# A change to a kernel

A Trainium2 kernel in raw Bass. Each change is traced through the code before it is run; then its result is given, and at the end why.

## The inputs

From the reference program:

~~~python
kernel_name = 'mk_hybrid_d1_jaxref_r8_83f3b5'
~~~

The reference program's inputs, by name, type and shape:

~~~text
L0_attn_a_x: float32 [4, 1024, 128]
L0_attn_a_W_qkv: float32 [384, 128]
L0_attn_a_b_qkv: float32 [384]
L0_attn_a_W_out: float32 [128, 128]
L0_attn_a_b_out: float32 [128]
L0_attn_b_w_qkvff: float32 [640, 128]
L0_attn_b_w_gated: float32 [128, 128]
L0_attn_b_b_gated: float32 [128]
L0_attn_b_w_proj: float32 [128, 128]
L0_attn_b_b_proj: float32 [128]
L0_attn_b_gn_w: float32 [128]
L0_attn_b_gn_b: float32 [128]
L0_attn_b_w_ff: float32 [128, 256]
L0_attn_b_rms_w: float32 [128]
L0_ffn_router_w: float32 [128, 8]
L0_ffn_w1: float32 [8, 128, 512]
L0_ffn_b1: float32 [8, 512]
L0_ffn_w2: float32 [8, 512, 128]
L0_ffn_b2: float32 [8, 128]
L0_ffn_sw1: float32 [128, 512]
L0_ffn_sb1: float32 [512]
L0_ffn_sw2: float32 [512, 128]
L0_ffn_sb2: float32 [128]
~~~

## The kernel

This version passes the check below. Parts that the changes do not touch are left out, as marked.

~~~python
from contextlib import ExitStack
import concourse.bass as bass
from concourse import mybir
F32 = mybir.dt.float32
BF16 = mybir.dt.bfloat16
ALU = mybir.AluOpType
ACT = mybir.ActivationFunctionType
AX = mybir.AxisListType
P = 128
D = 128
BATCH, SEQ = 4, 1024
TOKENS = BATCH * SEQ
TILES = TOKENS // P
CH = 512
CT = CH // P
# ... lines 16 to 19 left out
JH = 4
GROUPS = BATCH * HEADS // JH
QROWS = 6 * HD
AROWS = QROWS + 3
KT = SEQ // P
VW = 32
U32 = mybir.dt.uint32
EXPERTS = 8
# ... lines 28 to 30 left out
SLOTS = EXPERTS * CAP
# ... lines 32 to 36 left out
RL = 128
GN_EPS = 1e-5
class Count:
    def __init__(self, eng, sem, turn=0, each=0):
        self.eng, self.sem, self.turn, self.each, self.n = eng, sem, turn, each, 0
    def mark(self, ins, by=1):
        ins.then_inc(self.sem, by)
        self.n += by
    def settle(self, eng=None):
        (eng or self.eng).wait_ge(self.sem, self.turn * self.each + self.n)
class Buffers:
    pass
def ring(stack, make, name, n, shape, dt):
    return [stack.enter_context(make(f"{name}{i}", shape, dt)) for i in range(n)]
def load_stage(nc, T, I, S):
    with ExitStack() as st:
        loaded = st.enter_context(nc.semaphore("ld_loaded"))
        weights = st.enter_context(nc.semaphore("ld_weights"))
        blank = st.enter_context(nc.semaphore("ld_blank"))
        zeroed = st.enter_context(nc.semaphore("ld_zeroed"))
        block = st.enter_context(nc.Block())
        xt = I["x"].rearrange("b (t p) d -> p (b t) d", p=P)
        @block.sync
        def _(sp):
            for c in range(CHUNKS):
                sp.dma_start(T.X[:, CT * c:CT * (c + 1), :], xt[:, CT * c:CT * (c + 1), :]).then_inc(loaded, 16)
# ... lines 63 to 65 left out
            sp.dma_start(T.sb2[:, :], I["b2"][EXPERTS, :].partition_broadcast(P)).then_inc(loaded, 16)
            sp.dma_start(T.places[:, :], I["places"]).then_inc(loaded, 16)
            sp.wait_ge(zeroed, 1)
            for e in range(EXPERTS + 1):
                sp.dma_start(S.xe[e * CAP:(e + 1) * CAP, :].rearrange("(p t) d -> p (t d)", p=P),
                             T.spare[0][:, 0:CAP // P * D]).then_inc(T.filled, 16)
            sp.dma_start(S.eo[SLOTS:SLOTS + P, :], T.spare[0][:, 0:D]).then_inc(T.filled, 16)
            sp.wait_ge(loaded, 16 * (CHUNKS + 5))
        @block.scalar
        def _(act):
            act.dma_start(T.sw1[:, :], I["w1"][EXPERTS, :, :]).then_inc(weights, 16)
            act.dma_start(T.sw2[:, :, :], I["w2"][EXPERTS, :, :].rearrange("(c p) h -> p c h", p=P)).then_inc(weights, 16)
            act.dma_start(T.rw[:, :], I["rw"]).then_inc(weights, 16)
            act.dma_start(T.sb1[:, :], I["b1"][EXPERTS, :, :]).then_inc(weights, 16)
            act.wait_ge(weights, 16 * 4)
        @block.vector
        def _(dve):
            dve.memset(T.spare[0][:, :], 0.0).then_inc(zeroed, 1)
        @block.gpsimd
        def _(pool):
            pool.memset(T.ident[:, :], 0.0).then_inc(blank, 1)
            pool.memset(T.ones[:, :], 1.0)
            pool.wait_ge(blank, 1)
            pool.affine_select(out=T.ident[:, :], in_=T.ident[:, :], compare_op=ALU.not_equal, fill=1.0,
                               base=0, pattern=[[-1, P]], channel_multiplier=1).then_inc(blank, 1)
def norm_stage(nc, T, tag, turn=True):
    with ExitStack() as st:
        sem = lambda n: st.enter_context(nc.semaphore(f"{tag}_{n}"))
        spread, root, xh_ready, turned, copied = map(
            sem, ("spread", "root", "xh_ready", "turned", "copied"))
        pst = ring(st, nc.psum_tensor, f"{tag}_ps", 2, [P, CH], F32)
        bn = st.enter_context(nc.sbuf_tensor(f"{tag}_bn", [P, TILES, 6], F32))
        block = st.enter_context(nc.Block())
        @block.vector
        def _(dve):
            with dve.Fori(0, TILES // CT) as i:
                t = i * CT
                for k in range(CT):
                    nc.vector.bn_stats(bn[:, bass.ds(t + k, 1), :].rearrange("p t s -> p (t s)"),
                                       T.X[:, bass.ds(t + k, 1), :].rearrange("p t d -> p (t d)")).then_inc(spread, 1)
# ... lines 106 to 130 left out
            with dve.Fori(0, CHUNKS // 2) as i:
                for a in range(2):
                    for k in range(CT):
                        t = i * (2 * CT) + (a * CT + k)
                        ins = nc.vector.tensor_scalar(T.XH[:, bass.ds(t, 1), :].rearrange("p t d -> p (t d)"), T.X[:, bass.ds(t, 1), :].rearrange("p t d -> p (t d)"),
                                                      T.mv[:, bass.ds(t, 1), 0:1].rearrange("p t s -> p (t s)"),
                                                      T.rs[:, bass.ds(t, 1)], ALU.subtract, ALU.mult)
                    ins.then_inc(xh_ready, 1)
        @block.tensor
        def _(pe):
            if not turn:
                return
            for c in range(CHUNKS):
                pe.wait_ge(xh_ready, c + 1)
                pe.wait_ge(copied, c + 1)
                for k in range(CT):
                    ins = nc.tensor.transpose(pst[c % 2][:, k * P:(k + 1) * P], T.XH[:, c * CT + k, :], T.ident[:, :])
                ins.then_inc(turned, 1)
        @block.scalar
        def _(act):
            act.sem_inc(copied, 2)
# ... lines 152 to 157 left out
            with act.Fori(0, CHUNKS // 2) as i:
                for a in range(2):
                    act.wait_ge(turned, 2 * i + a + 1)
                    nc.scalar.copy(T.XT[:, bass.ds(i * (2 * CH) + a * CH, CH)], pst[a][:, :]).then_inc(copied, 1)
def qkv_stage(nc, T, I, S):
    with ExitStack() as st:
        sem = lambda n: st.enter_context(nc.semaphore(f"qkv_{n}"))
        weights, projected, evacuated, vturned, vkept, split, cleared = map(
            sem, ("weights", "projected", "evacuated", "vturned", "vkept", "split", "cleared"))
        stored = [sem("stored0"), sem("stored1")]
        chain = sem("chain")
        wqkv = st.enter_context(nc.sbuf_tensor("qkv_w", [P, 3, D], F32))
        bqkv = st.enter_context(nc.sbuf_tensor("qkv_b", [P, 3], F32))
        zero = st.enter_context(nc.sbuf_tensor("qkv_zero", [QROWS, 8, SEQ], BF16))
        QK = ring(st, nc.sbuf_tensor, "qkv_qk", 2, [P, 2, CH], F32)
        R = ring(st, nc.sbuf_tensor, "qkv_r", 2, [P, 2, CH], F32)
        VT = ring(st, nc.sbuf_tensor, "qkv_vt", 2, [P, CH], F32)
        part = ring(st, nc.sbuf_tensor, "qkv_part", 2, [P, 3, 2, CH], BF16)
        ps = [ring(st, nc.psum_tensor, f"qkv_ps{w}", 2, [P, CH], F32) for w in range(3)]
        pvt = ring(st, nc.psum_tensor, "qkv_pvt", 2, [P, CH], F32)
        block = st.enter_context(nc.Block())
# ... lines 179 to 182 left out
        def _(sp):
            sp.dma_start(wqkv[:, :, :], I["w_qkv"]).then_inc(weights, 16)
            sp.dma_start(bqkv[:, :], I["b_qkv"]).then_inc(weights, 16)
            for a in range(2):
                sp.sem_inc(stored[a], 16)
            with sp.Fori(0, BATCH) as b:
                for a in range(2):
                    sp.wait_ge(split, 2 * b + a + 1)
                    for r in range(6):
                        for s, w, n in ((sq, 0, QP[r]), (sk, 1, KP[r])):
                            sp.dma_start(s[bass.ds(b * HEADS, HEADS), r, :, a * CH:(a + 1) * CH],
                                         part[a][:, n, w, :]).then_inc(stored[a], 16)
            sp.wait_ge(cleared, 1)
            for s in (S.q, S.k):
                sp.dma_start(s[GROUPS:GROUPS + 2, :, :, :].rearrange("g j r t -> r (g j) t"), zero[:, :, :]).then_inc(weights, 16)
            sp.wait_ge(weights, 64)
            for a in range(2):
                sp.wait_ge(stored[a], BATCH * 12 * 16 + 16)
        @block.tensor
        def _(pe):
            pe.wait_ge(weights, 32)
            with pe.Fori(0, BATCH) as b:
                for a in range(2):
                    c = 2 * b + a
                    pe.wait_ge(evacuated, 3 * c + 3)
                    for w in (2, 0, 1):
                        nc.tensor.matmul(ps[w][a][:, :], wqkv[:, w, :], T.XT[:, bass.ds(b * SEQ + a * CH, CH)],
                                         start=True, stop=True).then_inc(projected, 1)
                    pe.wait_ge(evacuated, 3 * c + 7)
                    pe.wait_ge(vkept, c + 1)
                    for k in range(CT):
                        ins = nc.tensor.transpose(pvt[a][:, k * P:(k + 1) * P], VT[a][:, k * P:(k + 1) * P], T.ident[:, :])
                    ins.then_inc(vturned, 1)
        @block.scalar
        def _(act):
            act.sem_inc(evacuated, 6)
            act.sem_inc(vkept, 2)
            act.wait_ge(weights, 32)
            with act.Fori(0, BATCH) as b:
                for a in range(2):
                    c = 2 * b + a
                    act.wait_ge(projected, 3 * c + 1)
                    nc.scalar.activation(VT[a][:, :], ps[2][a][:, :], ACT.Identity, bias=bqkv[:, 2:3]).then_inc(evacuated, 1)
                    act.wait_ge(chain, 6 * b + 3 * a + 2)
                    for w in range(2):
                        act.wait_ge(projected, 3 * c + 2 + w)
                        nc.scalar.activation(QK[a][:, w, :], ps[w][a][:, :], ACT.Identity,
                                             bias=bqkv[:, w:w + 1]).then_inc(evacuated, 1)
                    act.wait_ge(vturned, c + 1)
                    nc.scalar.copy(T.V[:, bass.ds(b * 4, 4), CT * a:CT * (a + 1), :],
                                   pvt[a][:, :].rearrange("p (t g e) -> p g t e", t=CT, g=4)).then_inc(vkept, 1)
        @block.vector
        def _(dve):
            dve.sem_inc(chain, 6)
            with dve.Fori(0, BATCH) as b:
                link = Count(dve, chain, b, 6)
                link.n = 6
                for a in range(2):
                    dve.wait_ge(evacuated, 6 * b + 3 * a + 9)
                    dve.wait_ge(stored[a], 12 * 16 * b + 16)
                    q, r, p = QK[a][:, :, :], R[a][:, :, :], part[a]
                    link.mark(nc.vector.tensor_copy(p[:, 0, :, :], q))
                    link.settle()
                    link.mark(nc.vector.tensor_tensor(r, q, p[:, 0, :, :], ALU.subtract))
                    link.settle()
                    link.mark(nc.vector.tensor_copy(p[:, 1, :, :], r))
                    link.settle()
                    nc.vector.tensor_tensor(p[:, 2, :, :], r, p[:, 1, :, :], ALU.subtract).then_inc(split, 1)
        @block.gpsimd
        def _(pool):
            pool.memset(zero[:, :, :], 0.0).then_inc(cleared, 1)
            pool.memset(T.V[:, GROUPS, :, :], 0.0)
            with pool.Fori(0, TILES // CT) as i:
                xs = T.X[:, bass.ds(i * CT, CT), :]
                pool.tensor_tensor(xs, xs, T.bo[:, :].unsqueeze(1).to_broadcast([P, CT, D]), ALU.add)
def attention_stage(nc, T, S):
    STEPS = 16
    EXPS = 2 * STEPS
    HIGHS = JH * KT * 2
    HALF = HIGHS // 2
# ... lines 263 to 271 stand in the diff
        o_stored = [sem("o_stored0"), sem("o_stored1")]
        free = T.XT[:, :].bitcast(BF16)
        hq = [free[:, e * JH * SEQ:(e + 1) * JH * SEQ].rearrange("p (j t) -> p j t", j=JH) for e in range(2)]
        hk = ring(st, nc.sbuf_tensor, "at_hk", 2, [P, 2, SEQ], BF16)
        eq = ring(st, nc.sbuf_tensor, "at_eq", 2, [P, JH, SEQ], BF16)
        ek = ring(st, nc.sbuf_tensor, "at_ek", 2, [P, 2, SEQ], BF16)
        prob = ring(st, nc.sbuf_tensor, "at_prob", 2, [P, JH, 2, CH], F32)
        prob += [T.spare[e][:, :].rearrange("p (j k q) -> p j k q", j=JH, k=2) for e in range(2)]
        vst = ring(st, nc.sbuf_tensor, "at_v", 2, [P, KT, JH, VW], F32)
        osb = ring(st, nc.sbuf_tensor, "at_o", 2, [P, CH], F32)
        hmax = ring(st, nc.sbuf_tensor, "at_hmax", 2, [P, JH * KT, 2], F32)
        low = ring(st, nc.sbuf_tensor, "at_low", 2, [P, JH * KT], F32)
# ... lines 284 to 292 stand in the diff
        @block.sync
        def _(sp):
            def load_high(g, e):
                for s, d in ((S.q, hq[e]), (S.k, hk[e])):
                    for h in range(2):
                        sp.dma_start(d[64 * h:64 * h + QROWS, h:JH:2, :] if d is hq[e] else d[64 * h:64 * h + QROWS, :, :],
                                     s[bass.ds(g, 1), h:JH:2, 0:QROWS, :].rearrange("g j r t -> (g r) j t")
                                     ).then_inc(high_loaded[e], 16)
            def load_group(g, e):
                for s, d in ((S.q, eq[e]), (S.k, ek[e])):
                    for h in range(2):
                        sp.dma_start(d[64 * h:64 * h + QROWS, h:JH:2, :] if d is eq[e] else d[64 * h:64 * h + QROWS, :, :],
                                     s[bass.ds(g, 1), h:JH:2, 0:QROWS, :].rearrange("g j r t -> (g r) j t")
                                     ).then_inc(loaded[e], 16)
            def load_rows(g, e, nth):
                sp.wait_ge(low_split, nth)
                for j in range(JH):
                    sp.dma_start(S.low[bass.ds(g, 1), j, :, :].rearrange("g r (t c) -> (g t) r c", c=P),
                                 lparts[e][KT * j:KT * (j + 1), :, :]).then_inc(rows_stored, 16)
                sp.wait_ge(rows_stored, nth * JH * 16)
                for h in range(2):
                    sp.dma_start(eq[e][64 * h + QROWS:64 * h + AROWS, h:JH:2, :],
                                 S.low[bass.ds(g, 1), h:JH:2, :, :].rearrange("g j r t -> (g r) j t")
                                 ).then_inc(rows_loaded[e], 16)
            def store_o(g, qc):
                for j in range(JH):
                    sp.dma_start(S.o[bass.ds(g, 1), j, :, qc * CH:(qc + 1) * CH].rearrange("g r t -> (g r) t"),
# ... lines 320 to 336 stand in the diff
                    sp.wait_ge(o_kept, 2 * g + 3)
                    store_o(g, 1)
                    load_rows(g + 1, 1 - a, g + 2)
                    sp.wait_ge(o_kept, 2 * g + 4)
                    store_o(g + 1, 0)
            sp.wait_ge(o_kept, 2 * GROUPS + 3)
            store_o(GROUPS, 1)
            for qc in range(2):
                sp.wait_ge(o_stored[qc], JH * 16 * (GROUPS + qc) + 16)
            for e in range(2):
                sp.wait_ge(high_loaded[e], 64 * (GROUPS // 2 + 1))
                sp.wait_ge(loaded[e], 64 * (GROUPS // 2 + 1 - e))
                sp.wait_ge(rows_loaded[e], 32 * (GROUPS // 2 + 1 - e))
# ... lines 350 to 370 stand in the diff
                for a in range(2):
                    g = g0 + a
                    pool.wait_ge(multiplied, 4 + 16 * g + 3)
# ... lines 374 to 390 stand in the diff
                                       eq[e][:, 2 * jp + i, qc * CH:(qc + 1) * CH], start=True, stop=True)
# ... lines 392 to 426 stand in the diff
                            pe.wait_ge(rows_loaded[e], g0 * 16 + 32)
                        if n == STEPS // 2:
                            pe.wait_ge(high_loaded[e], g0 * 32 + 128)
                        for i in range(2):
# ... lines 431 to 452 stand in the diff
                multiply(1, c, k)
        @block.scalar
        def _(act):
            act.sem_inc(exped, 2)
            act.sem_inc(o_kept, 2)
# ... lines 458 to 465 stand in the diff
                    g = g0 + a
                    for n in range(STEPS):
                        c = n // 2
                        if n % 2 == 0:
                            act.wait_ge(multiplied, 16 * g + 2 * c + 1)
                        for i in range(2):
# ... lines 472 to 497 stand in the diff
                nc.vector.tensor_copy(lparts[e][:, 0, :], bank).then_inc(chain, 1)
                dve.wait_ge(chain, links + 1)
                nc.vector.tensor_tensor(rest[e][:, :], bank, lparts[e][:, 0, :], ALU.subtract).then_inc(chain, 1)
                dve.wait_ge(chain, links + 2)
                nc.vector.tensor_copy(lparts[e][:, 1, :], rest[e][:, :]).then_inc(chain, 1)
# ... lines 503 to 517 stand in the diff
                    g, e = g0 + a, a
# ... lines 519 to 525 stand in the diff
def output_stage(nc, T, I, S):
    with ExitStack() as st:
        sem = lambda n: st.enter_context(nc.semaphore(f"out_{n}"))
        weights, inverted, divided, projected, added = map(
            sem, ("weights", "inverted", "divided", "projected", "added"))
        loaded = [sem("loaded0"), sem("loaded1")]
        wo = st.enter_context(nc.sbuf_tensor("out_w", [P, D], F32))
        OT = ring(st, nc.sbuf_tensor, "out_o", 2, [P, CH], F32)
        DN = ring(st, nc.sbuf_tensor, "out_dn", 2, [P, CH], F32)
        ps = ring(st, nc.psum_tensor, "out_ps", 2, [P, CH], F32)
        block = st.enter_context(nc.Block())
        so = S.o.rearrange("g j r t -> (g j) r t")
        @block.sync
        def _(sp):
            sp.dma_start(wo[:, :], I["w_out"]).then_inc(weights, 16)
            sp.wait_ge(weights, 16)
            with sp.Fori(0, BATCH) as b:
                for a in range(2):
                    sp.wait_ge(added, 2 * b + a + 1)
                    heads = so[bass.ds(b * HEADS + JH, HEADS), :, a * CH:(a + 1) * CH]
                    sp.dma_start(OT[a][:, :], heads[:, 0:HD, :]).then_inc(loaded[a], 16)
                    for r in range(HD):
                        sp.dma_start(DN[a][r:P:HD, :], heads[:, HD, :]).then_inc(loaded[a], 16)
        @block.vector
        def _(dve):
            dve.sem_inc(added, 2)
            with dve.Fori(0, BATCH) as b:
                for a in range(2):
                    c = 2 * b + a
                    dve.wait_ge(loaded[a], b * (16 * (HD + 1)) + 16 * (HD + 1))
                    nc.vector.reciprocal(DN[a][:, :], DN[a][:, :]).then_inc(inverted, 1)
                    dve.wait_ge(inverted, c + 1)
                    nc.vector.tensor_tensor(OT[a][:, :], OT[a][:, :], DN[a][:, :], ALU.mult).then_inc(divided, 1)
                    dve.wait_ge(projected, c + 1)
                    xs = T.X[:, bass.ds(c * CT, CT), :]
                    nc.vector.tensor_tensor(xs, ps[a][:, :].rearrange("p (t d) -> p t d", d=D), xs, ALU.add).then_inc(added, 1)
        @block.tensor
        def _(pe):
            pe.wait_ge(weights, 16)
            with pe.Fori(0, BATCH) as b:
                for a in range(2):
                    c = 2 * b + a
                    pe.wait_ge(divided, c + 1)
                    for k in range(CT):
                        ins = nc.tensor.matmul(ps[a][:, k * D:(k + 1) * D], OT[a][:, k * P:(k + 1) * P], wo[:, :],
                                               start=(k == 0), stop=(k == CT - 1), skip_group_check=True)
                    ins.then_inc(projected, 1)
def gate_stage(nc, T, I, S):
    N, E = TILES, EXPERTS
    with ExitStack() as st:
        gate_no[0] += 1
        tag = f"gate{gate_no[0]}"
        sem = lambda n: st.enter_context(nc.semaphore(f"{tag}_{n}"))
        logged, copied, turned, shifted, exped, masked, placed, chain = map(
            sem, ("logged", "copied", "turned", "shifted", "exped", "masked", "placed", "chain"))
        sb = lambda n, shape: st.enter_context(nc.sbuf_tensor(f"{tag}_{n}", shape, F32))
        LG = sb("lg", [E, TOKENS])
        L, G, K2, EQ = (sb(n, [P, N, E]) for n in ("l", "g", "k2", "eq"))
        M = sb("m", [P, N, 2, E])
        KEEP = sb("keep", [P, N, 2, E])
        A, B, POS = (sb(n, [P, N, 2, E]) for n in ("a", "b", "pos"))
        top, tot, den = sb("top", [P, N]), sb("tot", [P, N]), sb("den", [P, N])
        cnt = sb("cnt", [P, E])
        place = sb("place", [P, N, 2])
        psl = ring(st, nc.psum_tensor, f"{tag}_psl", 4, [P, CH], F32)
        pst, psa, psb = (st.enter_context(nc.psum_tensor(f"{tag}_{n}", [P, CH], F32)) for n in ("pst", "psa", "psb"))
        block = st.enter_context(nc.Block())
        @block.tensor
        def _(pe):
            for c in range(CHUNKS):
                if c >= 4:
                    pe.wait_ge(copied, c - 3)
                nc.tensor.matmul(psl[c % 4][0:E, :], T.rw[:, :], T.XT[:, c * CH:(c + 1) * CH],
                                 start=True, stop=True).then_inc(logged, 1)
            pe.wait_ge(copied, CHUNKS)
            for t in range(N):
                ins = nc.tensor.transpose(pst[:, t * E:(t + 1) * E], LG[:, t * P:(t + 1) * P], T.ident[0:E, 0:E])
            ins.then_inc(turned, 1)
            pe.wait_ge(masked, 1)
            m = M[:, :, :, :].rearrange("p t k e -> p (t k e)")
# ... lines 606 to 608 left out
        def _(act):
            for c in range(CHUNKS):
                act.wait_ge(logged, c + 1)
                nc.scalar.copy(LG[:, c * CH:(c + 1) * CH], psl[c % 4][0:E, :]).then_inc(copied, 1)
# ... lines 613 to 615 left out
        def _(dve):
            link = Count(dve, chain)
            wide = lambda a: a.unsqueeze(2).to_broadcast([P, N, E])
            rank = T.rank[:, :].unsqueeze(1).to_broadcast([P, N, E])
            def step(ins):
                link.mark(ins)
                link.settle()
            def first_best(out, key, best):
                step(nc.vector.tensor_tensor(EQ[:, :, :], key, wide(best), ALU.is_equal))
                step(nc.vector.tensor_tensor(EQ[:, :, :], EQ[:, :, :], rank, ALU.mult))
                step(nc.vector.tensor_reduce(top[:, :], EQ[:, :, :], AX.X, ALU.max))
# ... lines 627 to 629 left out
            step(nc.vector.tensor_reduce(top[:, :], lg, AX.X, ALU.max))
# ... lines 631 to 637 left out
            step(nc.vector.tensor_reduce(den[:, :], K2[:, :, :], AX.X, ALU.max))
# ... lines 639 to 641 left out
            step(nc.vector.tensor_reduce(tot[:, :], G[:, :, :], AX.X, ALU.add))
# ... lines 643 to 663 left out
            step(nc.vector.tensor_reduce(T.weight[:, :, :].rearrange("p t k -> p (t k)"), flat(A), AX.X, ALU.add))
# ... lines 665 to 670 left out
            step(nc.vector.tensor_reduce(place[:, :, :].rearrange("p t k -> p (t k)"), flat(POS), AX.X, ALU.add))
# ... lines 672 to 674 left out
def experts_stage(nc, T, I, S, tag):
    ROUTED = 2 * len(PARTS)
    TURNS = EXPERTS // 2
    WEIGHTS = 4
    RING = 2 * BATCH_ROWS
    with ExitStack() as st:
        sem = lambda n: st.enter_context(nc.semaphore(f"{tag}_{n}"))
        first, silued, second, kept, turned, x_turned, shared_done, added = map(
            sem, ("first", "silued", "second", "kept", "turned", "x_turned", "shared_done", "added"))
        wloaded = [sem("wloaded0"), sem("wloaded1")]
        xloaded = [sem(f"xloaded{r}") for r in range(3)]
        stored = [sem("stored0"), sem("stored1")]
# ... lines 687 to 696 left out
        ps1 = ring(st, nc.psum_tensor, f"{tag}_ps1", 4, [P, CH], F32)
        ps2 = ring(st, nc.psum_tensor, f"{tag}_ps2", 2, [P, CH], F32)
        pt = ring(st, nc.psum_tensor, f"{tag}_pt", 2, [P, CH], F32)
        block = st.enter_context(nc.Block())
# ... lines 701 to 737 left out
        def _(pe):
# ... lines 739 to 742 left out
            def down(c, k, w, tiles):
                pe.wait_ge(kept, c + 1)
                for f in range(FT):
                    pe.wait_ge(silued, c * FT + FT + f + 1)
                    for t in range(tiles):
                        ins = nc.tensor.matmul(ps2[k][:, t * D:(t + 1) * D], hid[k][:, f, t * P:(t + 1) * P], w(f),
                                               start=(f == 0 and t == 0), stop=(f == FT - 1 and t == tiles - 1),
                                               skip_group_check=True)
                ins.then_inc(second, 1)
            def turn(i, n):
# ... lines 753 to 756 left out
                for t in range(tiles):
                    ins = nc.tensor.transpose(pt[m % 2][:, t * P:(t + 1) * P], xin[m % 3][:, t, :], T.ident[:, :])
                ins.then_inc(turned, 1)
# ... lines 760 to 781 left out
        def _(act):
# ... lines 783 to 787 left out
            act.sem_inc(silued, FT)
            act.sem_inc(second, 2)
# ... lines 790 to 799 left out
        def _(dve):
            dve.sem_inc(kept, 2)
            dve.sem_inc(x_turned, 2)
            with dve.Fori(0, CHUNKS // 2) as i:
                for a in range(2):
# ... lines 805 to 811 left out
                    xs = T.X[:, bass.ds(i * (2 * CT) + a * CT, CT), :]
# ... lines 813 to 835 left out
            for g in range(2 * TILES):
# ... lines 837 to 840 left out
                xs = T.X[:, g // 2, :]
# ... lines 842 to 857 left out
def retention_stage(nc, T, I):
    NT = SEQ // RL
    HT = NT // 2
    TURNS = 4 + 3 * NT + 2
    WIDES = 6 + NT
    with ExitStack() as st:
        sem = lambda n: st.enter_context(nc.semaphore(f"rt_{n}"))
        (x_ready, turned, t_kept, projected, q_read, v_kept, decayed_qk, scored, masked, y_done, y_read,
         outered, m_free, wide, wide_kept, var_ready, rooted, yn_ready, gated, x_plus, chain, blank) = map(sem, (
             "x_ready", "turned", "t_kept", "projected", "q_read", "v_kept", "decayed_qk", "scored", "masked",
             "y_done", "y_read", "outered", "m_free", "wide", "wide_kept", "var_ready", "rooted", "yn_ready",
             "gated", "x_plus", "chain", "blank"))
        rotated = sem("rotated")
        loaded = sem("loaded")
        sb = lambda n, shape: st.enter_context(nc.sbuf_tensor(f"rt_{n}", shape, F32))
# ... lines 873 to 877 left out
        XH, XR = sb("xh", [P, NT, D]), sb("xr", [P, NT, D])
# ... lines 879 to 883 left out
        VS = ring(st, nc.sbuf_tensor, "rt_vs", 4, [P, HEADS, 32], F32)
        QT = [T.XT[:, e * 4 * CH:(e + 1) * 4 * CH].rearrange("p (i j t) -> p i j t", i=4, j=4) for e in range(2)]
        KTr = ring(st, nc.sbuf_tensor, "rt_kt", 2, [P, 4, RL], F32)
        QDT = ring(st, nc.sbuf_tensor, "rt_qdt", 3, [P, RL], F32)
        YP = sb("yp", [P, 4, RL])
        pick = T.ident[:, :].rearrange("p (j e) -> p j e", e=32)[:, :, 0:HD]
# ... lines 890 to 892 left out
        YT, GY = sb("yt", [P, CH]), sb("gy", [P, CH])
        mu, var = sb("mu", [P, HT * HEADS]), sb("var", [P, HT * HEADS])
        pt = ring(st, nc.psum_tensor, "rt_pt", 2, [P, CH], F32)
        pss = ring(st, nc.psum_tensor, "rt_ps", 2, [P, CH], F32)
        pq, py, pw, pm = (st.enter_context(nc.psum_tensor(f"rt_{n}", [P, CH], F32)) for n in ("pq", "py", "pw", "pm"))
        block = st.enter_context(nc.Block())
# ... lines 899 to 914 left out
        def _(pe):
            pe.wait_ge(loaded, 16 * LOADS)
            with pe.Fori(0, BATCH) as b:
                uses = [0]
                def turn_into(rows, src):
                    n = uses[0]
                    pe.wait_ge(t_kept, b * TURNS + n + 1)
                    for k, piece in enumerate(src):
                        ins = nc.tensor.transpose(pt[n % 2][0:rows, k * P:(k + 1) * P], piece, T.ident[:, :])
                    ins.then_inc(turned, 1)
                    uses[0] += 1
# ... lines 926 to 943 left out
                def values(k):
                    pe.wait_ge(wide_kept, b * WIDES + use_of_values(k) + 1)
                    pe.wait_ge(v_kept, b * NT + k + 2)
                    for i in range(4):
                        pe.wait_ge(masked, (b * NT + k) * 4 + i + 3)
                        for j in range(4):
                            ins = nc.tensor.matmul(pw[32 * j:32 * (j + 1), i * RL:(i + 1) * RL], VS[k % 4][:, 4 * i + j, :],
                                                   SM[k % 2][:, i, j, :], start=True, stop=True,
                                                   tile_position=(0, 32 * j), skip_group_check=True)
                    ins.then_inc(wide, 1)
                def gather(k):
# ... lines 955 to 962 left out
                    for i in range(4):
                        ins = nc.tensor.matmul(py[:, o + i * 32:o + (i + 1) * 32], YP[:, i, :], pick,
                                               start=(k == 0 and i == 0), stop=(i == 3), skip_group_check=True)
                    ins.then_inc(y_done, 1)
# ... lines 967 to 975 left out
                def finish(half):
# ... lines 977 to 979 left out
                    for k in range(HT):
# ... lines 981 to 984 left out
                        ins = nc.tensor.matmul(out, GY[:, k * P:(k + 1) * P], wp[:, :], start=False, stop=(k == HT - 1),
                                               skip_group_check=True)
                    ins.then_inc(outered, 1)
# ... lines 988 to 1023 left out
                assert uses[0] == TURNS
        @block.scalar
        def _(act):
            act.sem_inc(t_kept, 2)
            act.sem_inc(v_kept, 1)
            act.sem_inc(wide_kept, 1)
            act.wait_ge(loaded, 16 * LOADS)
            with act.Fori(0, BATCH) as b:
                uses = [0]
                def keep(out, cols=CH, **how):
                    n = uses[0]
                    act.wait_ge(turned, b * TURNS + n + 1)
                    nc.scalar.activation(out, pt[n % 2][:, 0:cols], ACT.Identity, **how).then_inc(t_kept, 1)
                    uses[0] += 1
                def keep_v(k):
                    act.wait_ge(q_read, b * NT + k + 2)
                    nc.scalar.copy(VS[k % 4][:, :, 0:HD], pq[:, 2 * D:3 * D].rearrange("p (h e) -> p h e", e=HD)
                                   ).then_inc(v_kept, 1)
                def keep_qk(k):
                    n = uses[0]
                    act.wait_ge(turned, b * TURNS + n + 1)
                    for j in range(4):
                        rows = slice(32 * j, 32 * (j + 1))
                        ins = nc.scalar.copy(QT[k % 2][rows, :, j, :], pt[n % 2][rows, :].rearrange("p (i t) -> p i t", t=RL))
                    ins.then_inc(t_kept, 1)
                    uses[0] += 1
                    keep(KTr[k % 2][:, :, :].rearrange("p i t -> p (i t)"))
                    keep(QDT[k % 3][:, :], RL)
                def keep_values(k):
                    act.wait_ge(wide, b * WIDES + use_of_values(k) + 1)
                    nc.scalar.copy(YP[:, :, :].rearrange("p i t -> p (i t)"), pw[:, :]).then_inc(wide_kept, 1)
# ... lines 1055 to 1063 left out
                def keep_y():
                    keep(YT[:, :], scale=cols[:, 1:2], bias=cols[:, 2:3])
                for n in range(4):
                    half = slice(n // 2 * CH, (n // 2 + 1) * CH)
                    if n % 2:
                        keep(XRT[:, half], scale=cols[:, 0:1])
                    else:
                        keep(XHT[:, half])
# ... lines 1072 to 1090 left out
        def _(dve):
            dve.sem_inc(q_read, 1)
            dve.sem_inc(masked, 2)
            dve.sem_inc(y_read, 1)
            dve.sem_inc(m_free, 1)
            dve.wait_ge(loaded, 16 * LOADS)
            dve.wait_ge(blank, 5 + 4)
            with dve.Fori(0, BATCH) as b:
                CHAIN = NT * 2 + (NT - 2) + 2 * 6
                link = Count(dve, chain, b, CHAIN)
                def step(ins):
                    link.mark(ins)
                    link.settle()
                def normalise(n):
                    half, dst, inv = n // 2, (XH, XR)[n % 2], (T.rs, T.ri)[n % 2]
                    for k in range(half * HT, (half + 1) * HT):
                        t = b * NT + k
                        ins = nc.vector.tensor_scalar(dst[:, k, :], T.X[:, bass.ds(t, 1), :].rearrange("p t d -> p (t d)"),
                                                      T.mv[:, bass.ds(t, 1), 0:1].rearrange("p t s -> p (t s)"),
                                                      inv[:, bass.ds(t, 1)], ALU.subtract, ALU.mult)
                    ins.then_inc(x_ready, 1)
# ... lines 1112 to 1137 left out
                def group_norm_a(half):
                    dve.wait_ge(y_done, b * NT + (half + 1) * HT)
                    y = py[:, :].rearrange("p (h d) -> p h d", d=HD)
                    step(nc.vector.tensor_reduce(mu[:, :], y, AX.X, ALU.add))
# ... lines 1142 to 1146 left out
                    step(nc.vector.tensor_reduce(var[:, :], YN[:, :, :], AX.X, ALU.add))
# ... lines 1148 to 1153 left out
                def add(half):
                    dve.wait_ge(x_plus, b * 2 + half + 1)
                    xs = T.X[:, bass.ds(b * NT + half * HT, HT), :]
# ... lines 1157 to 1216 left out
def block_kernel(nc, I, out, upto=99):
    T, S = Buffers(), Buffers()
    with ExitStack() as st:
        sb = lambda n, shape, dt=F32: st.enter_context(nc.sbuf_tensor(n, shape, dt))
        T.X, T.XT = sb("X", [P, TILES, D]), sb("XT", [P, TOKENS])
        T.V = sb("V", [P, GROUPS + 1, KT, JH * HD])
        T.XH = T.V[:, 0:GROUPS, :, :].rearrange("p g t e -> p (g t e)").rearrange("p (t d) -> p t d", d=D)
        T.ident, T.ones, T.upper, T.bo = (sb(n, [P, P]) for n in ("ident", "ones", "upper", "bo"))
        T.rank = sb("rank", [P, EXPERTS])
        T.mv, T.sd, T.rs, T.ri = sb("mv", [P, TILES, 2]), sb("sd", [P, TILES]), sb("rs", [P, TILES]), sb("ri", [P, TILES])
        T.spare = [sb(f"spare{e}", [P, TOKENS]) for e in range(2)]
        T.sw1, T.sw2, T.rw = sb("sw1", [P, FF]), sb("sw2", [P, FT, D]), sb("rw", [P, EXPERTS])
        T.sb1, T.sb2, T.places = sb("sb1", [P, FT]), sb("sb2", [P, D]), sb("places", [P, EXPERTS + 1])
        T.weight, T.row = sb("weight", [P, TILES, 2]), sb("row", [P, TILES, 2], U32)
        T.filled = st.enter_context(nc.semaphore("filled"))
        T.scattered = {n: st.enter_context(nc.semaphore(f"{n}_scattered")) for n in ("ex2", "ex4")}
        T.gathered = {n: [st.enter_context(nc.semaphore(f"{n}_gathered{r}")) for r in range(2)] for n in ("ex2", "ex4")}
        dr = lambda n, shape, dt=F32: nc.dram_tensor(n, shape, dt, kind="Internal").ap()
        S.q, S.k = (dr(n, [GROUPS + 2, JH, QROWS, SEQ], BF16) for n in ("s_q", "s_k"))
        S.low = dr("s_low", [GROUPS + 1, JH, 3, SEQ], BF16)
        S.o = dr("s_o", [GROUPS + 1, JH, HD + 1, SEQ])
        S.xe = dr("s_xe", [(EXPERTS + 1) * CAP, D])
# ... lines 1239 to 1256 left out
        with nc.semaphore("written") as written, nc.Block() as block:
            @block.sync
            def _(sp):
                xo = out.rearrange("b (t p) d -> p (b t) d", p=P)
                for c in range(CHUNKS):
                    sp.dma_start(xo[:, CT * c:CT * (c + 1), :], T.X[:, CT * c:CT * (c + 1), :]).then_inc(written, 16)
                sp.wait_ge(written, 16 * CHUNKS)
def _arrange(v):
# ... lines 1265 to 1268 left out
    o = {
# ... lines 1270 to 1275 left out
        "b1": np.concatenate([g[f + "b1"], g[f + "sb1"][None]]).reshape(EXPERTS + 1, FT, P).transpose(0, 2, 1),
        "b2": np.concatenate([g[f + "b2"], g[f + "sb2"][None]]),
        "places": np.concatenate([np.arange(EXPERTS)[None] * CAP - SLOTS - np.arange(P)[:, None],
                                  SLOTS + np.arange(P)[:, None]], axis=1).astype(np.float32),
        "upper": np.triu(np.ones((P, P), np.float32), 1),
        "rank": np.arange(EXPERTS, 0, -1).astype(np.float32),
# ... lines 1282 to 1313 left out
def build(nc, arrays, upto=99):
    I = {}
    for name, x in arrays.items():
        I[name] = nc.dram_tensor(f"in_{name}", x.shape, mybir.dt.from_np(x.dtype), kind="ExternalInput").ap()
    out = nc.dram_tensor("out_x", (BATCH, SEQ, D), F32, kind="ExternalOutput").ap()
# ... lines 1319 to 1327 left out
~~~

## The check

Each version is built for the chip and then run in the instruction-level simulator with its race detector on. The run must end, and the outputs must be finite and agree with the reference within bounds. A version can fail by a data race, a semaphore race, a deadlock, NaN or inf, wrong values, a read of memory that it has not written, or a refusal by the build. The simulator fills memory that was never written with NaN and refuses most reads of bytes that still belong to an earlier tile.

## Change 1, to the kernel above

~~~diff
--- before.py
+++ after.py
@@ -263,9 +263,9 @@
     with ExitStack() as st:
         sem = lambda n: st.enter_context(nc.semaphore(f"at_{n}"))
         (scored, exped, multiplied, o_kept, high_scored, high_kept, low_ready, low_turned, low_split,
-         v_staged, chain, blanked) = map(sem, (
+         v_staged, chain, blanked, zeroed) = map(sem, (
              "scored", "exped", "multiplied", "o_kept", "high_scored", "high_kept", "low_ready",
-             "low_turned", "low_split", "v_staged", "chain", "blanked"))
+             "low_turned", "low_split", "v_staged", "chain", "blanked", "zeroed"))
         high_loaded = [sem("high_loaded0"), sem("high_loaded1")]
         loaded = [sem("loaded0"), sem("loaded1")]
         rows_stored, rows_loaded = sem("rows_stored"), [sem("rows_loaded0"), sem("rows_loaded1")]
@@ -284,9 +284,13 @@
         rest = ring(st, nc.sbuf_tensor, "at_rest", 2, [JH * KT, P], F32)
         lparts = ring(st, nc.sbuf_tensor, "at_lparts", 2, [JH * KT, 3, P], BF16)
         ps = ring(st, nc.psum_tensor, "at_ps", 2, [P, 2, CH], F32)
-        pso = ring(st, nc.psum_tensor, "at_pso", 2, [P, CH], F32)
-        psh = ring(st, nc.psum_tensor, "at_psh", 2, [P, CH], F32)
+        pso = st.enter_context(nc.psum_tensor("at_pso", [P, CH], F32))
+        psh = ring(st, nc.psum_tensor, "at_psh", 3, [P, CH], F32)
         block = st.enter_context(nc.Block())
+        def high_banks(uses):
+            return [u % 3 for u in range(uses - 1)] + [1]
+        FIRST_BANKS = high_banks(HIGHS + HALF + 1)
+        TURN_BANKS = high_banks(2 * (HIGHS + 1))
         def high_units(first, last):
             for n in range(first, last):
                 yield n % JH, n // (2 * JH), n // JH % 2
@@ -320,17 +324,19 @@
                                  osb[qc][VW * j:VW * j + HD + 1, :]).then_inc(o_stored[qc], 16)
             for qc in range(2):
                 sp.sem_inc(o_stored[qc], 16)
-            sp.wait_ge(blanked, 4)
+            sp.wait_ge(blanked, 2)
+            sp.wait_ge(zeroed, 2)
             load_high(0, 0)
             load_high(1, 1)
-            sp.wait_ge(blanked, 8)
+            sp.wait_ge(blanked, 4)
+            sp.wait_ge(zeroed, 4)
             load_group(0, 0)
             load_rows(0, 0, 1)
             with sp.Fori(0, GROUPS // 2) as turn:
                 g0 = turn * 2
                 for a in range(2):
                     g = g0 + a
-                    sp.wait_ge(high_kept, 2 + HIGHS * g + HIGHS)
+                    sp.wait_ge(high_kept, HIGHS * g + HIGHS)
                     load_high(g + 2, a)
                     sp.wait_ge(exped, EXPS * g + 2)
                     load_group(g + 1, 1 - a)
@@ -350,21 +356,16 @@
         @block.gpsimd
         def _(pool):
             for e in range(2):
-                pool.memset(hq[e].bitcast(F32), 0.0).then_inc(blanked, 1)
                 pool.memset(hk[e][:, :, :].bitcast(F32), 0.0).then_inc(blanked, 1)
             for e in range(2):
-                pool.memset(eq[e][:, :, :].bitcast(F32), 0.0).then_inc(blanked, 1)
                 pool.memset(ek[e][:, :, :], 1.0).then_inc(blanked, 1)
             for e in range(2):
                 pool.memset(vst[e][:, :, :, :], 1.0).then_inc(blanked, 1)
-            pool.wait_ge(T.filled, 16 * (EXPERTS + 2))
-            for e in range(2, 4):
-                pool.memset(prob[e], 0.0).then_inc(blanked, 1)
             def stage_v(g, e):
                 pool.tensor_copy(vst[e][:, :, :, 0:HD],
                                  T.V[:, bass.ds(g, 1), :, :].rearrange("p g t (j e) -> p (g t) j e", e=HD)
                                  ).then_inc(v_staged, 1)
-            pool.wait_ge(blanked, 12)
+            pool.wait_ge(blanked, 6)
             stage_v(0, 0)
             with pool.Fori(0, GROUPS // 2) as turn:
                 g0 = turn * 2
@@ -374,17 +375,29 @@
                     stage_v(g + 1, 1 - a)
         @block.tensor
         def _(pe):
-            used = [0]
+            holder = [None] * 3
+            banks, base, index = [], [0], [0]
+            def free_bank():
+                bank = banks.pop(0)
+                kind, nth = holder[bank] or (None, 0)
+                if kind == "high":
+                    pe.wait_ge(high_kept, base[0] + nth + 1)
+                if kind == "low":
+                    pe.wait_ge(chain, nth)
+                return bank
             def high(e, unit):
                 j, qt, kh = unit
-                nc.tensor.matmul(psh[used[0] % 2][:, :], hq[e][:, j, qt * P:(qt + 1) * P],
+                bank = free_bank()
+                nc.tensor.matmul(psh[bank][:, :], hq[e][:, j, qt * P:(qt + 1) * P],
                                  hk[e][:, j // 2, kh * CH:(kh + 1) * CH],
                                  start=True, stop=True).then_inc(high_scored, 1)
-                used[0] += 1
+                holder[bank] = ("high", index[0])
+                index[0] += 1
             def turn_low(e, nth):
+                bank = free_bank()
                 pe.wait_ge(low_ready, nth)
-                nc.tensor.transpose(psh[used[0] % 2][0:JH * KT, 0:P], low[e][:, :], T.ident[:, :]).then_inc(low_turned, 1)
-                used[0] += 1
+                nc.tensor.transpose(psh[bank][0:JH * KT, 0:P], low[e][:, :], T.ident[:, :]).then_inc(low_turned, 1)
+                holder[bank] = ("low", 3 * nth - 1)
             def score(e, n, i, k):
                 qc, kp, jp = n // 8, n % 8 // 2, n % 2
                 ins = nc.tensor.matmul(ps[i][:, k, :], ek[e][:, jp, (2 * kp + k) * P:(2 * kp + k + 1) * P],
@@ -392,35 +405,36 @@
                 if k == 1:
                     ins.then_inc(scored, 1)
             def multiply(e, c, k):
-                qc, kt = c // 4, 2 * (c % 4) + k
+                kt = 2 * (c % 4) + k
                 for j in range(JH):
-                    ins = nc.tensor.matmul(pso[qc][VW * j:VW * (j + 1), :], vst[e][:, kt, j, :],
+                    ins = nc.tensor.matmul(pso[VW * j:VW * (j + 1), :], vst[e][:, kt, j, :],
                                            prob[c % 4][:, j, k, :], start=(kt == 0), stop=(kt == KT - 1))
                 ins.then_inc(multiplied, 1)
             pe.sem_inc(multiplied, 4)
-            pe.wait_ge(blanked, 12)
+            pe.wait_ge(blanked, 6)
+            pe.wait_ge(zeroed, 6)
             for j in range(JH):
-                nc.tensor.matmul(pso[1][VW * j:VW * (j + 1), :], vst[1][:, 0, j, :], prob[3][:, j, 0, :],
+                nc.tensor.matmul(pso[VW * j:VW * (j + 1), :], vst[1][:, 0, j, :], prob[3][:, j, 0, :],
                                  start=True, stop=False)
+            banks += FIRST_BANKS
             pe.wait_ge(high_loaded[0], 64)
             for n, unit in enumerate(high_units(0, HIGHS)):
-                pe.wait_ge(high_kept, n + 1)
                 high(0, unit)
             pe.wait_ge(high_loaded[1], 64)
             for n, unit in enumerate(high_units(0, HALF)):
-                pe.wait_ge(high_kept, HIGHS + n + 1 + (n == 4))
-                if n == 5:
-                    pe.wait_ge(chain, 2)
                 high(1, unit)
                 if n == 3:
-                    pe.wait_ge(high_kept, HIGHS + n + 2)
                     turn_low(0, 1)
             start = HIGHS + HALF
+            banks += TURN_BANKS
+            index[0] = 0
+            holder[:] = [("high", -4), ("high", -1), ("high", -2)]
             with pe.Fori(0, GROUPS // 2) as turn:
                 g0 = turn * 2
                 for a in range(2):
                     g, e = g0 + a, a
                     todo = [(1 - e, u) for u in high_units(HALF, HIGHS)] + [(e, u) for u in high_units(0, HALF)]
+                    base[0] = start + HIGHS * g0
                     for n in range(STEPS):
                         if n == 0:
                             pe.wait_ge(loaded[e], g0 * 32 + 64)
@@ -431,22 +445,17 @@
                             pe.wait_ge(exped, EXPS * g + 2 * n + i + 1)
                             for k in range(2):
                                 score(e, n, i, k)
-                                m = 4 * n + 2 * i + k
-                                pe.wait_ge(high_kept, start + HIGHS * g + m + 1 + (m == HALF + 4))
-                                if m == HALF + 5:
-                                    pe.wait_ge(chain, 3 * g + 5)
-                                high(*todo[m])
+                                high(*todo[4 * n + 2 * i + k])
                             if i == 0:
                                 if n == 3:
                                     pe.wait_ge(v_staged, g + 1)
                                 if n in (3, 11):
-                                    pe.wait_ge(o_kept, 2 * g + 2 + (n == 11))
+                                    pe.wait_ge(o_kept, 2 * g + 3 + (n == 11))
                                 if n < 3:
                                     multiply(1 - e, (6, 7, 7)[n], (1, 0, 1)[n])
                                 else:
                                     multiply(e, (n - 3) // 2, (n - 3) % 2)
                         if n == STEPS // 2:
-                            pe.wait_ge(high_kept, start + HIGHS * g + 4 * n + 4 + 1)
                             turn_low(1 - e, g + 2)
             pe.wait_ge(exped, 2 + EXPS * GROUPS)
             for c, k in ((6, 1), (7, 0), (7, 1)):
@@ -458,8 +467,8 @@
             def keep(qc, before, done):
                 act.wait_ge(multiplied, done)
                 act.wait_ge(o_stored[qc], before + 16)
-                nc.scalar.copy(osb[qc][:, :], pso[qc][:, :]).then_inc(o_kept, 1)
-            act.wait_ge(blanked, 12)
+                nc.scalar.copy(osb[qc][:, :], pso[:, :]).then_inc(o_kept, 1)
+            act.wait_ge(zeroed, 6)
             with act.Fori(0, GROUPS // 2) as turn:
                 g0 = turn * 2
                 for a in range(2):
@@ -472,26 +481,31 @@
                             act.wait_ge(scored, EXPS * g + 2 * n + i + 1)
                             nc.scalar.activation(prob[c % 4][:, 2 * (n % 2) + i, :, :], ps[i][:, :, :], ACT.Exp,
                                                  scale=HD ** -0.5).then_inc(exped, 1)
-                        if n == 3:
-                            keep(1, g * (JH * 16), 16 * g + 7)
-                        if n == 11:
-                            keep(0, g * (JH * 16), 16 * g + 15)
+                            if n == 2 and i == 0:
+                                keep(1, g * (JH * 16), 16 * g + 7)
+                            if n == 10 and i == 0:
+                                keep(0, g * (JH * 16), 16 * g + 15)
             keep(1, GROUPS * JH * 16, 16 * GROUPS + 7)
         @block.vector
         def _(dve):
-            dve.sem_inc(high_kept, 2)
-            used = [0]
+            for e in range(2):
+                dve.memset(hq[e].bitcast(F32), 0.0).then_inc(zeroed, 1)
+            for e in range(2):
+                dve.memset(eq[e][:, :, :].bitcast(F32), 0.0).then_inc(zeroed, 1)
+            dve.wait_ge(T.filled, 16 * (EXPERTS + 2))
+            for e in range(2, 4):
+                dve.memset(prob[e], 0.0).then_inc(zeroed, 1)
+            banks = []
             def take(e, unit, nth):
                 j, qt, kh = unit
                 dve.wait_ge(high_scored, nth)
-                nc.vector.tensor_reduce(hmax[e][:, KT * j + qt, kh:kh + 1], psh[used[0] % 2][:, :], AX.X,
+                nc.vector.tensor_reduce(hmax[e][:, KT * j + qt, kh:kh + 1], psh[banks.pop(0)][:, :], AX.X,
                                         ALU.max).then_inc(high_kept, 1)
-                used[0] += 1
             def lowest(e, kept):
                 dve.wait_ge(high_kept, kept)
                 nc.vector.tensor_reduce(low[e][:, :], hmax[e][:, :, :], AX.X, ALU.max, negate=True).then_inc(low_ready, 1)
             def split_low(e, nth, links, rows):
-                bank = psh[used[0] % 2][0:JH * KT, 0:P]
+                bank = psh[banks.pop(0)][0:JH * KT, 0:P]
                 dve.wait_ge(low_turned, nth)
                 if rows is not None:
                     dve.wait_ge(rows_stored, rows)
@@ -503,15 +517,16 @@
                 dve.wait_ge(chain, links + 3)
                 nc.vector.tensor_tensor(lparts[e][:, 2, :], rest[e][:, :], lparts[e][:, 1, :],
                                         ALU.subtract).then_inc(low_split, 1)
-                used[0] += 1
+            banks += FIRST_BANKS
             for n, unit in enumerate(high_units(0, HIGHS)):
                 take(0, unit, n + 1)
-            lowest(0, 2 + HIGHS)
+            lowest(0, HIGHS)
             for n, unit in enumerate(high_units(0, HALF)):
                 take(1, unit, HIGHS + n + 1)
                 if n == 3:
                     split_low(0, 1, 0, None)
             start = HIGHS + HALF
+            banks += TURN_BANKS
             with dve.Fori(0, GROUPS // 2) as turn:
                 g0 = turn * 2
                 for a in range(2):
@@ -519,7 +534,7 @@
                     todo = [(1 - e, u) for u in high_units(HALF, HIGHS)] + [(e, u) for u in high_units(0, HALF)]
                     for m in range(HIGHS):
                         if m == HALF:
-                            lowest(1 - e, 2 + start + HIGHS * g + HALF)
+                            lowest(1 - e, start + HIGHS * g + HALF)
                         take(*todo[m], start + HIGHS * g + m + 1)
                         if m == HALF + 3:
                             split_low(1 - e, g + 2, 3 * g + 3, g * (JH * 16) + JH * 16)
~~~

### Trace

1. The diff in order.
 - Semaphores: `at_zeroed` is added.
 - PSUM: `pso` shrinks from two banks to one, `psh` grows from two to three; `high_banks`, `FIRST_BANKS` and `TURN_BANKS` are new.
 - SP: the opening waits split over `blanked` 2/4 and `zeroed` 2/4; the `high_kept` wait loses its offset of 2.
 - Pool: the memsets of `hq`, `eq`, `prob[2..3]` and the `T.filled` wait leave; `blanked` ends at 6.
 - PE: `free_bank` replaces the hand-written `high_kept`/`chain` waits; `multiply` uses the one `pso`; its `o_kept` wait rises by 1.
 - ACT: both `keep` calls move to after the first exp of n=2 and n=10; the opening wait is `zeroed` 6.
 - DVE: takes over the memsets, drops `sem_inc(high_kept, 2)`, pops banks from lists.

2. Constants: JH=4, KT=8, so HIGHS=64, HALF=32. KT=1024/128. `VW*j` gives partitions 0, 32, 64, 96. PSUM: `ps` is 2 tensors of 4 KiB (4 banks), `pso` 1, `psh` 3, eight in all, 16 KiB per partition. It was 4+2+2 before, so it fits.

3. Do both engines pop the same bank for each use? FIRST_BANKS has 97 entries: u%3 for u=0..95, then 1. PE makes 64 highs, 4 highs, one transpose, 28 highs = 97. DVE makes 64 takes, 4 takes, one split, 28 takes = 97. The transpose is use 68 on both, bank 2. TURN_BANKS has 130 entries: u%3 for 0..128, then 1. Each of two groups has 64 highs and one transpose. PE calls `turn_low` after n=8, that is after 36 highs. DVE splits after m=35, also 36 takes. Uses 36 and 101 match, banks 0 and 2. Both lists are emptied exactly.

4. Does `free_bank` protect the first phase? Uses 0 to 2 have holder None on banks just entered behind a new Block. Use 3 takes bank 0, holder ("high", 0), wait `high_kept` >= 1: the take of high 0. Use 68 takes bank 2, last held by use 65 = high 65, wait 66. It then stores ("low", 2). Use 71 takes bank 2 and waits `chain` >= 2; the two reads of the bank are the `tensor_copy` (chain 1) and the subtract (chain 2). Use 96 takes bank 1, held by use 94 = high 93, wait 94. Each wait is on the exact last reader.

5. Are the hand-written holders at the loop entry right? After use 96: bank 1 holds high 95, bank 2 use 95 = high 94, bank 0 use 93 = high 92. Against start=96 these are -1, -2, -4, matching `[("high", -4), ("high", -1), ("high", -2)]`. At the end of a turn: use 129 = high 127 on bank 1, use 128 = high 126 on bank 2, use 126 = high 124 on bank 0; against 128, again -1, -2, -4. `base[0] = start + HIGHS * g0` advances by 128 per trip, and `index` runs 0..127 over both groups, so keeping g0 rather than g is right. First trip, use 0 waits 96-4+1=93, which is the take of high 92. A middle trip with g0=8 waits 605; high 604 = 96+512-4. The last trip, g0=14, has base 992.

6. Low holder in the loop: nth=g+2 gives `3*nth-1` = 3g+5. DVE uses links=3g+3, so its second link makes 3g+5. Use 36 (bank 0) is reused at 39, use 101 (bank 2) at 104, both in the same trip, so no stale loop value crosses the back edge.

7. Removed offset of 2 on `high_kept`. SP waits `HIGHS * g + HIGHS`: group g's highs are 64g..64g+63, all kept, so `hq[a]`/`hk[a]` are free. `lowest(0, HIGHS)` waits all 64. In the loop, 96+64g+32 = 64(g+2) is every take of group g+1. Each count includes only takes already issued.

8. Single `pso`. Multiplies in group g: n=0..2 finish the earlier half (kt 5, 6, 7), n=3..10 run kt 0..7 for qc 0, n=11..15 run kt 0..4 for qc 1. `multiplied` starts at 4, so after n=2 it is 16g+7 and after n=10 it is 16g+15, the values `keep(1)` and `keep(0)` wait for. Can PE start the next half during the copy? n=3 waits `o_kept` 2g+3 = initial 2, 2g earlier keeps and this group's first; n=11 waits 2g+4. The old 2g+2 would not have been enough with one bank; the new one is exact. The seed matmul starts kt 0 on zeros, kt 7 closes it at n=2 of g=0, and kt 0 restarts at n=3. The four tiles of j sit in four quadrants; the Trainium skill's PSUM page says the written bits are per bank and quadrant, so the four groups do not clear each other.

9. Does moving `keep` into the i loop deadlock? ACT at n=2, i=0 has finished 5 exps, `exped` = 32g+7. PE's n=2, i=0 scores need 32g+5, so it reaches its multiply without help from the blocked ACT. PE's n=2, i=1 needs 32g+6. PE's n=3, i=0 needs 32g+7, present, and then waits for the keep, which of PE's work needs only the n=2 multiply. At n=10 the needs are 32g+21, held before; n=11 needs 32g+23, given by the exp ahead of the keep. No cycle there.

10. `o_stored`: `keep(1)` of g needs 64g+16, from `store_o(0..g-1, 1)`, all in SP trips before g. `keep(0)` needs stores of g in trip g-1, which depend on `low_split` g+1 from group g-1. PE highs near n=10 depend on DVE, whose split needs `rows_stored` 64g+64, from `load_rows(g)` in trip g-1. All point backwards. Tail: 4+256+3=263 equals 16*16+7, and `o_kept` reaches 35 = 2*16+3.

11. Moved memsets. `hq` (in `T.XT`) and `hk`: SP waits `zeroed` 2 and `blanked` 2, the first two of each engine's order. `eq`, `ek`: 4 and 4. PE waits 6 and 6 before reading `vst[1]` and `prob[3]`. ACT writes `prob[2..3]`, zeroed by DVE, covered by `zeroed` 6; its dropped `blanked` wait guards nothing it touches. `prob[2]` is `T.spare[0]`, source of the fill DMAs: DVE waits `T.filled` 160 for 10 DMAs of 16. Pool waits `blanked` 6 before `stage_v` overwrites `vst[0]`. VectorE memsets of SBUF fp32 are legal.

12. `prob` reuse: n=3 reads `prob[0]`, needs 4 exps; the score wait has 32g+7, so 5. ACT's wait 16g+2c+1 before writing is unchanged and counts the multiply of c-4: for c=0, 4+16(g-1)+13 = 16g+1.

13. No fault was found. The riskiest access is the start of a new accumulation into the single `pso` at n=3 and n=11 beside ACT's copy, closed by `pe.wait_ge(o_kept, 2 * g + 3 + (n == 11))`; next is the bank 0 reuse over the back edge, closed by the -4 holder. The forecast is a pass.

Verdict before the run: it passes the check (chance of passing: 93 in 100).

### Result

The version passed the check.

## Why change 1 passed

A near version deadlocked:

~~~text
DeadlockException: Deadlock detected!
simulate(): machine quiescent with 9 timeline(s) still parked — deadlock:
  Core 0: PE waits for DVE, DVE waits for PE.
  The program has branches, so an instruction said to be still to come may never run.
  Core 0: PE is stuck at I-1353 (Matmult, kernel.py:391): at_high_kept (Sem131) is 99 and must be >= 193. DVE I-2919 (TensorReduce, kernel.py:501) adds 1 on each pass of its loop, and DVE is stuck in that loop at I-2931; 127 more instructions would add to it.
[cut]
~~~

From that version to this one:

~~~diff
--- before.py
+++ after.py
@@ -428,4 +428,5 @@
             start = HIGHS + HALF
             banks += TURN_BANKS
+            index[0] = 0
             holder[:] = [("high", -4), ("high", -1), ("high", -2)]
             with pe.Fori(0, GROUPS // 2) as turn:
~~~

It holds. The place most likely to break is `free_bank()` on PE. It waits `pe.wait_ge(high_kept, base[0] + nth + 1)`, where `nth` comes from `index[0]`. That counter stands at 64 + 32 = 96 when the opening phase ends, and `base[0] = start + HIGHS * g0` already contains those 96 through `start`. The line `index[0] = 0` keeps them from being counted twice.

With it, uses 0, 1 and 2 of the first trip wait for 93, 96 and 95 through the seeded holders -4, -1 and -2. Use 3 returns to bank 0, held by high 0 of the trip, and waits for 96 + 0 + 1 = 97, the take that frees the bank.

The near version differs only by lacking that line. Uses 0 to 2 still pass, so DVE raises `at_high_kept` to 96 + 3 = 99. Use 3 then finds holder 96 and waits for 96 + 96 + 1 = 193. The message gives exactly these values: 99, "must be >= 193". DVE has no further score to take until PE issues one, so each waits for the other.

The deciding rule comes from the code: a wait target must count only increments that can happen before the waiting instruction. The message confirms it.

On a chip. No chip run of this version is shown, and a pass in the simulator leaves that open.

The trace in hindsight. The forecast was right. Step 5 decided it: seeds -4, -1, -2 against start 96, the first wait of 93, and `index` running 0..127 over the trip. It relied on the counter reset without quoting `index[0] = 0`, the line whose absence deadlocks the near version. Steps 3, 4 and 6 closed the matching bank order and the low holder, and steps 8 and 9 the single `pso`.

The last trip g0=14 in step 5 and the tail in step 10 need 16 groups; `HEADS` is defined in left-out lines, though the retention code's `4 * i + j` supports 16 heads. The pass leaves no doubt of the trace open in the simulator.

To carry over. When hand-written semaphore targets are replaced by a counter plus a loop base, check at loop entry that the counter is reset if the base already holds the opening count. Compute the first wait that uses a holder recorded inside the loop, not only those that use seeded holders.
